# A change to a kernel

A Trainium2 kernel in raw Bass. Each change is traced through the code before it is run; then its result is given, and at the end why.

## The inputs

The reference program's inputs, by name, type and shape:

~~~text
x: float32 [128, 32, 128]
ctx_1024: float32 [128, 257, 128]
mask_1x1xSxS2_ik0: int32 [1, 1, 32, 257]
L0_xattn_Wq: float32 [128, 128]
L0_xattn_bq: float32 [128]
L0_xattn_Wk: float32 [128, 128]
L0_xattn_bk: float32 [128]
L0_xattn_Wv: float32 [128, 128]
L0_xattn_bv: float32 [128]
L0_xattn_Wo: float32 [128, 128]
L0_xattn_bo: float32 [128]
L0_attn_u_w: float32 [128, 384]
L0_attn_u_b: float32 [384]
L0_attn_v_w: float32 [128, 384]
L0_attn_v_b: float32 [384]
L0_attn_o_w: float32 [384, 128]
L0_attn_o_b: float32 [128]
L0_attn_pos_w: float32 [1, 64]
L0_attn_pos_b: float32 [64]
L0_attn_lw0: float32 [64, 64]
L0_attn_lb0: float32 [64]
L0_attn_lw1: float32 [64, 64]
L0_attn_lb1: float32 [64]
L0_attn_lw2: float32 [64, 64]
L0_attn_lb2: float32 [64]
L0_attn_out_w: float32 [64, 384]
L0_attn_out_b: float32 [384]
L0_ffn_gate_weight: float32 [8, 128]
L0_ffn_w_gate: float32 [8, 64, 128]
L0_ffn_w_up: float32 [8, 64, 128]
L0_ffn_w_down: float32 [8, 128, 64]
L0_ffn_ws_gate: float32 [128, 128]
L0_ffn_ws_up: float32 [128, 128]
L0_ffn_ws_down: float32 [128, 128]
L1_xattn_Wq: float32 [128, 128]
L1_xattn_bq: float32 [128]
L1_xattn_Wk: float32 [128, 128]
L1_xattn_bk: float32 [128]
L1_attn_W_in: float32 [512, 128]
L1_attn_conv_w: float32 [256, 1, 4]
L1_attn_conv_b: float32 [256]
L1_attn_W_x: float32 [33, 256]
L1_attn_W_dt: float32 [256, 1]
L1_attn_b_dt: float32 [256]
L1_attn_A_log: float32 [16]
L1_attn_D_param: float32 [256]
L1_attn_W_out: float32 [128, 256]
L1_attn_ln_g: float32 [256]
L1_attn_ln_b: float32 [256]
L1_ffn_P_w: float32 [64, 128]
L1_ffn_U1: float32 [12, 64]
L1_ffn_U2: float32 [12, 64]
L1_ffn_U3: float32 [12, 64]
L1_ffn_W1: float32 [12, 128, 128]
L1_ffn_W2: float32 [12, 128, 128]
L1_ffn_b2: float32 [12, 128]
~~~

## The kernel

This version passes the check below. Parts that the changes do not touch are left out, as marked.

~~~python
import numpy as np
from contextlib import ExitStack
import concourse.bass as bass
import concourse.mybir as mybir
F32 = mybir.dt.float32
BF16 = mybir.dt.bfloat16
I32 = mybir.dt.int32
ALU = mybir.AluOpType
ACT = mybir.ActivationFunctionType
AX = mybir.AxisListType
P = 128
NB, S, D = 128, 32, 128
S2 = 257
BT = P // S
T = NB // BT
BANK = 512
EPS = 1e-5
XH, XD = 16, 8
CH = 4
# ... lines 20 to 24 left out
    def sem(name):
        g.sems.append(nc.alloc_semaphore(f"{prefix}_{name}"))
        return g.sems[-1]
# ... lines 28 to 33 left out
    def sb(name, shape, dt=F32):
        return ctx.enter_context(nc.sbuf_tensor(f"{prefix}_{name}", shape, dt))
# ... lines 36 to 40 left out
        sem = sem_maker(nc, g, "ld")
        x_in, stats_done = sem("x_in"), sem("stats_done")
        block = ctx.enter_context(nc.Block())
        @block.sync
        def _(sp):
            sp.dma_start(g.x[:, :, :], g.dram["x"].rearrange("(t b) s d -> (b s) t d", b=BT)).then_inc(x_in, 16)
            sp.dma_start(g.ident[:, :], g.dram["c_ident"]).then_inc(x_in, 16)
            sp.wait_ge(x_in, 32)
        @block.vector
        def _(dve):
            dve.wait_ge(x_in, 32)
            with dve.Fori(0, T) as t:
                nc.vector.bn_stats(g.bn[:, t, :], g.x[:, t, :]).then_inc(stats_done, 1)
            dve.wait_ge(stats_done, T)
def norm_coefficients(nc, g, act, dve, step, w, width=D):
# ... lines 56 to 73 left out
def stage_cross0(nc, g):
    scale = 1.0 / float(np.sqrt(XD))
    with ExitStack() as ctx:
        sem = sem_maker(nc, g, "x0")
        sb, ps = tensor_makers(nc, ctx, "x0")
        w_qkv = sb("w_qkv", [P, 3, D])
        w_o = sb("w_o", [P, D])
        w_om = sb("w_om", [P, CH, D])
        cols = sb("cols", [P, 3])
# ... lines 83 to 92 left out
        ctx_t = [sb(f"ctx_t{p}", [P, BT * S2]) for p in range(2)]
# ... lines 94 to 97 left out
        kT = [sb(f"kT{p}", [P, BT * S2]) for p in range(2)]
# ... lines 99 to 108 left out
        ctx_last = sb("ctx_last", [P, BT, CH])
        rsum_b = sb("rsum_b", [P, BT * CH, S])
        lnw = sb("lnw", [P, 4, T])
# ... lines 112 to 114 left out
        m_ps = ps("m_ps", [P, BANK])
        w_in, mask_in = sem("w_in"), sem("mask_in")
        ctx_in = [sem(f"ctx_in{p}") for p in range(2)]
        one_ready = sem("one_ready")
        prep_dve, prep_pe, ln_step = sem("prep_dve"), sem("prep_pe"), sem("ln_step")
        xn_ready, xnT_psum, xnT_sb = sem("xn_ready"), sem("xnT_psum"), sem("xnT_sb")
        qT_psum, q_sb, qblk_sb = sem("qT_psum"), sem("q_sb"), sem("qblk_sb")
        k_psum, k_sb = sem("k_psum"), sem("k_sb")
        tails_psum, tails_sb = sem("tails_psum"), sem("tails_sb")
        v_psum, v_sb = sem("v_psum"), sem("v_sb")
# ... lines 125 to 128 left out
        ctx_last_sb, rsum_b_sb = sem("ctx_last_sb"), sem("rsum_b_sb")
        o_done, o_sb, on_sb = sem("o_done"), sem("o_sb"), sem("on_sb")
        biased = sem("biased")
        out_psum, x_sb, stats_sb = sem("out_psum"), sem("x_sb"), sem("stats_sb")
        block = ctx.enter_context(nc.Block())
# ... lines 134 to 146 left out
            def load(t, p):
                sp.dma_start(ctx_t[p][:, :].rearrange("d (b k) -> d b k", b=BT),
                             g.dram["ctxT"][bass.ds(t * BT, BT)].rearrange("b d k -> d b k")).then_inc(ctx_in[p], 16)
# ... lines 150 to 199 left out
        def _(pe):
            mm, tr = nc.tensor.matmul, nc.tensor.transpose
            def fill_xnT(t):
                pe.wait_ge(xn_ready, t + 1)
                tr(m_ps[:, 0:P], xn[:, :], g.ident[:, :]).then_inc(xnT_psum, 1)
            def fill_qT(t):
                pe.wait_ge(xnT_sb, t + 1)
# ... lines 207 to 225 stand in the diff
                    ins = mm(m_ps[:, j * D:(j + 1) * D], ctx_t[p][:, b * S2 + k * P:b * S2 + k * P + P],
                             w_qkv[:, 2, :], start=True, stop=True)
                ins.then_inc(v_psum, 1)
# ... lines 229 to 235 stand in the diff
                    mm(s_ps[u % 2][:, j, 0:S2], qblk[p][:, c * P:(c + 1) * P], kT[p][:, b * S2:(b + 1) * S2],
# ... lines 237 to 248 left out
                ins.then_inc(pT_psum, 1)
# ... lines 250 to 255 stand in the diff
                    for j in range(2):
# ... lines 257 to 279 left out
            def tile(t, p, prev, nxt):
                for u in range(UN):
# ... lines 282 to 289 left out
                        turn(t, p, u - 1)
# ... lines 291 to 296 stand in the diff
                            fill_ptail(1 - p)
                    if u == 1 and prev:
# ... lines 299 to 303 left out
                    if u == 3:
                        if prev:
# ... lines 306 to 311 stand in the diff
                        pe.wait_ge(q_sb, t + 2)
                        fill_k(t + 1, 1 - p, 0)
# ... lines 314 to 320 stand in the diff
            pe.wait_ge(prep_dve, 8)
            mm(m_ps[:, 0:D], bv_b[:, :], w_o[:, :], start=True, stop=True).then_inc(prep_pe, 1)
# ... lines 323 to 332 stand in the diff
            with pe.Fori(0, T // 2 - 1) as i:
# ... lines 334 to 364 left out
            def tile(t, p, prev, nxt):
                for u in range(UN):
                    exps(t, p, u)
                    if u == 1 and prev:
                        copy_o(t - 1)
                    if u in (4, 5) and nxt:
                        copy_k(t + 1, 1 - p, u - 4)
                    if u in (6, 7) and nxt:
                        copy_v(t + 1, 1 - p, u - 6)
# ... lines 374 to 386 left out
        def _(dve):
            vec = nc.vector
            def norm(t):
                vec.tensor_scalar(xn[:, :], g.x[:, t, :], g.rstd[:, bass.ds(t, 1)], g.shift[:, bass.ds(t, 1)],
                                  ALU.mult, ALU.add).then_inc(xn_ready, 1)
# ... lines 392 to 394 left out
            def copy_q(t):
                if not (isinstance(t, int) and t == 0):
                    dve.wait_ge(qblk_sb, t)
                dve.wait_ge(qT_psum, t + 1)
# ... lines 399 to 407 stand in the diff
                dve.wait_ge(scores_psum, t * UN + u + 1)
                vec.tensor_reduce(neg_max[p][:, 2 * u:2 * u + 2], s_ps[u % 2][:, :, 0:S2], AX.X, ALU.max,
# ... lines 410 to 436 left out
            def tile(t, p, prev, nxt):
                if nxt:
                    norm(t + 1)
                for u in range(UN):
# ... lines 441 to 452 left out
                            recip(t - 1, 1 - p)
                    if u == 2 and prev:
# ... lines 455 to 469 stand in the diff
            vec.tensor_tensor(w_om[:, :, :], w_o[:, :].unsqueeze(1).to_broadcast([P, CH, D]),
                              headmask[:, :].unsqueeze(2).to_broadcast([P, CH, D]), ALU.mult).then_inc(prep_dve, 1)
# ... lines 472 to 480 left out
# ... lines 481 to 486 stand in the diff
            with dve.Fori(0, T // 2 - 1) as i:
# ... lines 488 to 497 left out
def split_row(vec, dve, done, base, src, masks, work, out):
    hi, rest, f = work
    n = [base]
    def run(ins):
        ins.then_inc(done, 1)
        n[0] += 1
        dve.wait_ge(done, n[0])
    run(vec.tensor_copy(hi, src))
    run(vec.tensor_tensor(rest, src, hi, ALU.subtract))
    run(vec.tensor_scalar(f, hi, masks[:, 0:1], None, ALU.mult))
    run(vec.tensor_copy(hi, rest))
    run(vec.tensor_tensor(rest, rest, hi, ALU.subtract))
    run(vec.scalar_tensor_tensor(f, hi, masks[:, 1:2], f, ALU.mult, ALU.add))
    run(vec.tensor_copy(hi, rest))
    run(vec.scalar_tensor_tensor(f, hi, masks[:, 2:3], f, ALU.mult, ALU.add))
    run(vec.tensor_copy(out, f))
    return n[0]
E1 = 3 * D
R0 = 64
CB = E1 // P
SRMS_EPS = 1e-8
GAMMA = 0.99
def stage_mixer0(nc, g):
    with ExitStack() as ctx:
        sem = sem_maker(nc, g, "m0")
        sb, ps = tensor_makers(nc, ctx, "m0")
        w_uv = sb("w_uv", [P, 2, E1])
# ... lines 525 to 533 stand in the diff
# ... lines 534 to 543 left out
        lnw = sb("lnw", [P, 4, T])
# ... lines 545 to 548 left out
        gated, gT = sb("gated", [P, E1]), sb("gT", [P, E1])
        m_ps = ps("m_ps", [P, BANK])
        t_ps = ps("t_ps", [P, BANK])
        uv_ps = [ps(f"uv_ps{n}", [P, BANK]) for n in range(2)]
        f_ps = [ps(f"f_ps{n}", [P, BANK]) for n in range(3)]
        y_ps = ps("y_ps", [P, BANK])
        w_in, line, ln_step, ready, bias_step = sem("w_in"), sem("line"), sem("ln_step"), sem("ready"), sem("bias_step")
        xn_ready, xnT_psum, xnT_sb = sem("xn_ready"), sem("xnT_psum"), sem("xnT_sb")
# ... lines 557 to 562 stand in the diff
            return g.dram[name].rearrange("(a n) -> a n", a=1)
        @block.sync
        def _(sp):
            def load(dst, src):
                sp.dma_start(dst, src).then_inc(w_in, 16)
            load(w_uv[:, 0, :], g.dram["L0_attn_u_w"])
            load(w_uv[:, 1, :], g.dram["L0_attn_v_w"])
# ... lines 570 to 576 stand in the diff
            load(cdft[:, :, :], g.dram["c_cdft"])
            load(pos[:, :], g.dram["c_pos"])
            load(pos_w[:, 0, :], g.dram["L0_attn_pos_w"])
            load(pos_w[:, 1, :], row("L0_attn_pos_b"))
            for n in range(3):
                load(lw[:, n, :], g.dram[f"L0_attn_lw{n}"])
            load(lb[:, :, :].rearrange("a n r -> a (n r)"), g.dram["c_lb"])
            load(out_w[:, :], g.dram["L0_attn_out_w"])
            load(out_b[:, :], row("L0_attn_out_b"))
        ROUND = 8
        @block.tensor
# ... lines 588 to 594 stand in the diff
                width = R0 if n < 4 else E1
# ... lines 596 to 598 left out
                mm(m_ps[0:S, 0:width], ones1[:, 0:S], bias, start=False, stop=True).then_inc(line, 1)
# ... lines 600 to 606 left out
            pe.wait_ge(bias_step, 9)
            def turn_xn(t):
                pe.wait_ge(xn_ready, t + 1)
                tr(m_ps[:, 0:P], xn[:, :], g.ident[:, :]).then_inc(xnT_psum, 1)
            def uv(t):
# ... lines 612 to 618 stand in the diff
# ... lines 619 to 631 left out
# ... lines 632 to 639 stand in the diff
                if nxt:
                    turn_xn(t + 1)
                transform(t)
                if nxt:
                    pe.wait_ge(u_sb, t + 1)
                    uv(t + 1)
                if prev:
                    if nxt:
                        pe.wait_ge(xnT_sb, t + 2)
                    project(t - 1)
                back(t)
                turn_gated(t)
# ... lines 652 to 662 left out
        def _(act):
# ... lines 664 to 673 left out
            def copy_gT(t):
                act.wait_ge(gT_psum, t + 1)
                nc.scalar.activation(gT[:, :], t_ps[:, 0:E1], ACT.Copy).then_inc(gT_sb, 1)
# ... lines 677 to 683 left out
# ... lines 684 to 694 stand in the diff
                dve.wait_ge(line, k + 3)
                vec.tensor_scalar(rr[:, n, 1:2], rr[:, n, 0:1], SRMS_EPS, None, ALU.add).then_inc(line, 1)
# ... lines 697 to 703 left out
            vec.tensor_copy(coef[:, :], m_ps[0:S, 0:E1]).then_inc(line, 1)
            dve.wait_ge(line, 4 * ROUND + 3)
            for n in range(3):
# ... lines 707 to 713 stand in the diff
# ... lines 714 to 716 left out
            def products(t):
                dve.wait_ge(sums_psum, t + 1)
                for n in range(3):
                    vec.tensor_tensor(prod[:, n, :], f_ps[n][:, 0:E1], mult[:, n, :], ALU.mult).then_inc(prod_sb, 1)
            def gate(t, p):
                dve.wait_ge(y_psum, t + 1)
# ... lines 723 to 728 stand in the diff
            def tile(t, p, prev, nxt):
                if nxt:
                    copy_xnT(t + 1)
                products(t)
                if nxt and not (isinstance(t, int) and t == T - 2):
                    norm(t + 2)
                if prev:
                    add_out(t - 1)
                gate(t, p)
# ... lines 738 to 750 left out
GT = 4
NG = T // GT
TOK = GT * P
NE, EI = 8, 64
RC = NE * EI // P
# ... lines 756 to 774 left out
    run(vec.tensor_copy(parts[0], hi), last=False)
    run(vec.tensor_tensor(rest, value, hi, ALU.subtract))
    run(vec.tensor_copy(hi, rest))
    run(vec.tensor_copy(parts[1], hi), last=False)
    run(vec.tensor_tensor(parts[2], rest, hi, ALU.subtract))
def stage_experts0(nc, g):
    with ExitStack() as ctx:
        sem = sem_maker(nc, g, "e0")
# ... lines 783 to 789 stand in the diff
        scores = sb("scores", [P, GT, NE + 8 - TOP0])
        r = {"sorted": sb("sorted", [P, GT, 8]), "taken": sb("taken", [P, GT, 8]),
             "marked": sb("marked", [P, GT, NE + 8 - TOP0]), "sel": sb("sel", [P, GT, NE])[:, :, :]}
# ... lines 793 to 799 stand in the diff
        g_ps = [ps(f"g_ps{p}", [P, BANK]) for p in range(2)]
        u_ps = [ps(f"u_ps{p}", [P, BANK]) for p in range(2)]
        w_ps = [ps(f"w_ps{p}", [P, BANK]) for p in range(2)]
        o_ps = ps("o_ps", [P, BANK])
        w_in, ln_step, pads = sem("w_in"), sem("ln_step"), sem("pads")
        xn_ready, xT_psum, xT_sb = sem("xn_ready"), sem("xT_psum"), sem("xT_sb")
        logits_psum, scores_sb, route = sem("logits_psum"), sem("scores_sb"), sem("route")
        wT_psum, wT_sb = sem("wT_psum"), sem("wT_sb")
# ... lines 808 to 810 left out
        N_LOADS = 5
        ROUTE_STEPS = 2 * GT + 13
        block = ctx.enter_context(nc.Block())
        @block.sync
        def _(sp):
            sp.dma_start(w_g[:, :, :].rearrange("p h n -> p (h n)"), g.dram["L0_gate_T"]).then_inc(w_in, 16)
            sp.dma_start(w_u[:, :, :].rearrange("p h n -> p (h n)"), g.dram["L0_up_T"]).then_inc(w_in, 16)
            sp.dma_start(w_d[:, :, :], g.dram["L0_down_T"].rearrange("(h p) n -> p h n", p=P)).then_inc(w_in, 16)
            sp.dma_start(w_r[:, :], g.dram["L0_ffn_gate_weight_T"]).then_inc(w_in, 16)
            sp.dma_start(spread[:, :, :].rearrange("r h n -> r (h n)"), g.dram["c_spread0"]).then_inc(w_in, 16)
# ... lines 821 to 901 left out
        def _(dve):
# ... lines 903 to 911 left out
            def routing(n):
# ... lines 913 to 928 left out
# ... lines 929 to 935 stand in the diff
                wait(dve, down, n * HC + h - 1)
                first = vec.tensor_tensor(hid[b][:, :], gate[b][:, :], u_ps[b][:, :], ALU.mult)
                if h < RC:
                    first.then_inc(mid_sb, 1)
                    dve.wait_ge(mid_sb, n * RC + h + 1)
                    vec.tensor_tensor(hid[b][:, :], hid[b][:, :], w_ps[b][:, :], ALU.mult).then_inc(hid_sb, 1)
# ... lines 942 to 950 left out
            def group(n, p, prev, nxt):
                for h in range(HC):
# ... lines 953 to 962 left out
                    if nxt and h == 4:
# ... lines 964 to 971 stand in the diff
# ... lines 972 to 991 left out
def stage_cross1(nc, g):
    inv = 1.0 / 32.0
    with ExitStack() as ctx:
        sem = sem_maker(nc, g, "x1")
        sb, ps = tensor_makers(nc, ctx, "x1")
        w_q, w_k = sb("w_q", [P, D]), sb("w_k", [P, D])
        cols = sb("cols", [P, 2])
        lnw = sb("lnw", [P, 4, T])
        ctx_t = [sb(f"ctx_t{p}", [P, BT, S2]) for p in range(2)]
# ... lines 1001 to 1012 left out
        w_in, ln_step = sem("w_in"), sem("ln_step")
        ctxT_in, ctx_in = ([sem(f"{n}{p}") for p in range(2)] for n in ("ctxT_in", "ctx_in"))
        xn_ready, xT_psum, xT_sb, q_psum, q_sb = (sem(n) for n in ("xn_ready", "xT_psum", "xT_sb", "q_psum", "q_sb"))
# ... lines 1016 to 1018 left out
        block = ctx.enter_context(nc.Block())
        W_LOADS = 4
# ... lines 1021 to 1095 left out
        def _(act):
            def step(t, p):
                o = 1 - p
                if inside(t + 2):
                    act.wait_ge(q_psum, t + 3)
                    nc.scalar.activation(qT[p][:, :], q_ps[:, 0:P], ACT.Identity, bias=cols[:, 0:1]).then_inc(q_sb, 1)
                if inside(t + 3):
                    act.wait_ge(xT_psum, t + 4)
                    nc.scalar.activation(xnT[o][:, :], x_ps[:, 0:P], ACT.Copy).then_inc(xT_sb, 1)
                if inside(t):
                    act.wait_ge(bias_sb, t + 1)
                    nc.scalar.activation(probs[p][:, :], s_ps[p][:, 0:S2], ACT.Exp, scale=inv, bias=bias[:, p:p + 1],
                                         accum_out=sums[:, p:p + 1]).then_inc(exp_sb, 1)
            norm_coefficients(nc, g, act, None, ln_step, lnw)
            act.wait_ge(w_in, 16 * W_LOADS)
            pipeline(act, step, 3, 0)
# ... lines 1112 to 1149 left out
DI, NS, TAPS = 256, 16, 4
DB = DI // P
# ... lines 1152 to 1156 left out
LN_Q = 4
def stage_scan1(nc, g):
    with ExitStack() as ctx:
        sb = tensor_makers(nc, ctx, "sc")[0]
# ... lines 1161 to 1166 left out
def scan_inputs(nc, g, uz, dt, xd):
    with ExitStack() as ctx:
        sem = sem_maker(nc, g, "si")
        sb, ps = tensor_makers(nc, ctx, "si")
        w_in_T = sb("w_in_T", [P, 2 * DI])
        taps = sb("taps", [P, TAPS, DI])
        w_c = sb("w_c", [P, TAPS, DI])
# ... lines 1174 to 1181 stand in the diff
        u = [sb(f"u{p}", [P, 2 * DI]) for p in range(2)]
        uT = [sb(f"uT{p}", [P, DI]) for p in range(2)]
# ... lines 1184 to 1190 stand in the diff
        block = ctx.enter_context(nc.Block())
        W_LOADS = 7
# ... lines 1193 to 1207 stand in the diff
            def step(t, p):
                if inside(t + 2):
                    pe.wait_ge(xn_ready, t + 3)
                    wait(pe, xT_sb, t + 2)
                    tr(x_ps[:, 0:P], xn[p % 2][:, :], g.ident[:, :]).then_inc(xT_psum, 1)
                if inside(t + 1):
                    pe.wait_ge(xT_sb, t + 2)
                    wait(pe, u_sb, t)
                    out = c_ps[(p + 1) % 2]
# ... lines 1217 to 1223 stand in the diff
                    pe.wait_ge(u_sb, t + 1)
# ... lines 1225 to 1228 left out
                if inside(t - 1):
                    pe.wait_ge(uT_sb, t)
                    wait(pe, xd_sb, t - 1)
# ... lines 1232 to 1238 stand in the diff
            def step(t, p):
# ... lines 1240 to 1242 left out
                    nc.scalar.activation(u[(p + 1) % 2][:, :], c_ps[(p + 1) % 2][:, :], ACT.Silu).then_inc(u_sb, 1)
# ... lines 1244 to 1249 stand in the diff
            for q in range(LN_Q):
# ... lines 1251 to 1261 left out
        def _(pool):
            def keep(t, p):
                pool.wait_ge(u_sb, t + 1)
                pool.sem_inc(waited, 1)
                nc.gpsimd.tensor_copy(uz[:, t, :], u[p][:, :]).then_inc(uz_sb, 1)
            with pool.Fori(0, T // 2) as i:
                keep(i * 2, 0)
                keep(i * 2 + 1, 1)
            pool.wait_ge(uz_sb, T)
        @block.vector
        def _(dve):
            vec = nc.vector
            def step(t, p):
                if inside(t + 3):
                    wait(dve, xT_psum, t + 2)
                    vec.tensor_scalar(xn[(p + 1) % 2][:, :], g.x[:, t + 3, :], g.rstd[:, bass.ds(t + 3, 1)],
                                      g.shift[:, bass.ds(t + 3, 1)], ALU.mult, ALU.add).then_inc(xn_ready, 1)
                if inside(t):
                    dve.wait_ge(uT_psum, t + 1)
                    vec.tensor_copy(uT[p % 2][:, :], u_ps[:, 0:DI]).then_inc(uT_sb, 1)
                if inside(t - 1):
                    dve.wait_ge(xd_psum, t)
                    vec.tensor_copy(xd[:, t - 1, :], d_ps[:, 0:XW]).then_inc(xd_sb, 1)
# ... lines 1285 to 1300 stand in the diff
                dve.wait_ge(ln_sb, q + 1)
                vec.scalar_tensor_tensor(dt[:, s, :], dt[:, s, :], 0.0, soft[:, s, :], ALU.max, ALU.add).then_inc(soft_sb, 1)
                dve.wait_ge(soft_sb, q + 1)
                vec.tensor_scalar(dt[:, s, :], dt[:, s, :], 1e-4, 10.0, ALU.max, ALU.min).then_inc(clip_sb, 1)
            dve.wait_ge(clip_sb, LN_Q)
def scan_states(nc, g, uz, dt, xd):
    with ExitStack() as ctx:
        sem = sem_maker(nc, g, "ss")
        sb, ps = tensor_makers(nc, ctx, "ss")
# ... lines 1310 to 1321 left out
        block = ctx.enter_context(nc.Block())
        @block.sync
        def _(sp):
            sp.dma_start(a[:, :], g.dram["L1_attn_A_log"].rearrange("(a n) -> a n", a=1).to_broadcast([P, NS])).then_inc(a_in, 16)
        @block.gpsimd
        def _(pool):
# ... lines 1328 to 1332 left out
            def add(t, p, q):
# ... lines 1334 to 1475 left out
        def _(pe):
            def unit(t, p, q):
                pe.wait_ge(h_sb, t * NQ + q + 1)
                pe.wait_ge(diag_sb, t * NQ + q + 1)
                if q == 0:
                    wait(pe, y_sb, t - 1)
                for m in range(NH):
                    ins = nc.tensor.matmul(y_ps[p][:, 0:DI], diag[q][:, m, :], h[q][:, m, :],
                                           start=(q == 0 and m == 0), stop=(q == NQ - 1 and m == NH - 1))
                ins.then_inc(y_psum, 1)
            for t in range(2):
                for q in range(NQ):
                    unit(t, t, q)
            with pe.Fori(1, T // 2) as i:
                for p in range(2):
                    for q in range(NQ):
                        unit(i * 2 + p, p, q)
# ... lines 1493 to 1495 left out
        sem = sem_maker(nc, g, "so")
        sb, ps = tensor_makers(nc, ctx, "so")
        ln_g, ln_b, d_p = sb("ln_g", [P, DI]), sb("ln_b", [P, DI]), sb("d_p", [P, DI])
        w_o = sb("w_o", [P, DB, D])
        lnw = sb("lnw", [P, 4, T])
# ... lines 1501 to 1505 left out
        w_in, stats, ln_step = sem("w_in"), sem("stats"), sem("ln_step")
        du_sb, skip_sb, yn_sb, mul_sb, add_sb, v_sb = (sem(n) for n in ("du_sb", "skip_sb", "yn_sb", "mul_sb", "add_sb", "v_sb"))
        vT_psum, vT_sb, o_psum, x_sb, moments = (sem(n) for n in ("vT_psum", "vT_sb", "o_psum", "x_sb", "moments"))
        block = ctx.enter_context(nc.Block())
        W_LOADS = 4
# ... lines 1511 to 1513 left out
        def _(sp):
            for dst, name in ((ln_g, "ln_g"), (ln_b, "ln_b"), (d_p, "D_param")):
                row = g.dram[f"L1_attn_{name}"].rearrange("(a n) -> a n", a=1)
                sp.dma_start(dst[:, :], row.to_broadcast([P, DI])).then_inc(w_in, 16)
            sp.dma_start(w_o[:, :, :], g.dram["L1_attn_W_out_T"].rearrange("(c p) n -> p c n", p=P)).then_inc(w_in, 16)
        @block.gpsimd
        def _(pool):
            def skips(n, p):
                wait(pool, add_sb, n - 1)
                nc.gpsimd.tensor_tensor(skip[p][:, :, :], uz[:, bass.ds(n * LN_Q, LN_Q), 0:DI], every(d_p), ALU.mult).then_inc(du_sb, 1)
                pool.wait_ge(du_sb, n + 1)
                nc.gpsimd.tensor_tensor(skip[p][:, :, :], skip[p][:, :, :], every(ln_b), ALU.add).then_inc(skip_sb, 1)
            pool.wait_ge(w_in, 16 * W_LOADS)
            skips(0, 0)
            skips(1, 1)
            with pool.Fori(1, NGS // 2) as i:
                skips(i * 2, 0)
                skips(i * 2 + 1, 1)
# ... lines 1532 to 1571 left out
        def _(act):
            norm_coefficients(nc, g, act, None, ln_step, lnw, DI)
            def copy(n, p):
                act.wait_ge(vT_psum, n + 1)
                for b in range(2):
                    nc.scalar.activation(vT[p][:, b, :], t_ps[:, b, :], ACT.Copy).then_inc(vT_sb, 1)
            with act.Fori(0, NGS // 2) as i:
                copy(i * 2, 0)
                copy(i * 2 + 1, 1)
# ... lines 1581 to 1610 left out
ME, MA = 12, 64
NR, TOP1 = 3, 3
MC = 2 * ME
def stage_experts1(nc, g):
    with ExitStack() as ctx:
        sem = sem_maker(nc, g, "e1")
# ... lines 1617 to 1624 stand in the diff
        xaT = sb("xaT", [MA, TOK])
# ... lines 1626 to 1629 left out
        ez, total, weight = sb("ez", [P, rows, ME]), sb("total", [P, rows]), sb("weight", [P, GT, NR, ME])
# ... lines 1631 to 1637 stand in the diff
        w_ps = [ps(f"w_ps{p}", [P, BANK]) for p in range(2)]
        h_ps, y_ps, o_ps = ps("h_ps", [P, BANK]), ps("y_ps", [P, BANK]), ps("o_ps", [P, BANK])
        w_in, ln_step, ready = sem("w_in"), sem("ln_step"), sem("ready")
        xn_ready, xT_psum, xT_sb, xa_psum, xa_sb = (sem(n) for n in ("xn_ready", "xT_psum", "xT_sb", "xa_psum", "xa_sb"))
        z_psum, route, exp_sb, waited = (sem(n) for n in ("z_psum", "route", "exp_sb", "waited"))
# ... lines 1643 to 1649 stand in the diff
        @block.sync
# ... lines 1651 to 1661 stand in the diff
            sp.wait_ge(x_out, 16 * NG)
        @block.tensor
        def _(pe):
            mm, tr = nc.tensor.matmul, nc.tensor.transpose
            def turn_x(n):
                pe.wait_ge(xn_ready, n * GT + GT)
# ... lines 1668 to 1685 left out
            def spread_weight(n, p, j):
# ... lines 1687 to 1694 stand in the diff
                if j == 0:
                    wait(pe, h_sb, n)
                mm([h_ps, y_ps][j // ME][:, :], w[:, j, :], scaled[j % 2][:, :], start=(j == 0),
                   stop=(j == ME - 1 or j == MC - 1)).then_inc(product, 1)
            def bias(n, p):
                wait(pe, y_sb, n)
                mm(y_ps[:, :], b2[:, :], w3T[p][:, :], start=True, stop=False).then_inc(b2_done, 1)
# ... lines 1702 to 1766 left out
        def _(dve):
# ... lines 1768 to 1803 left out
# ... lines 1804 to 1810 stand in the diff
                    dve.wait_ge(h_sb, n + 1)
                wait(dve, product, n * MC + j - 1)
                src = xnT[p] if j < ME else hT
                vec.tensor_tensor(scaled[j % 2][:, :], src[:, :], w_ps[j % 2][:, :], ALU.mult).then_inc(scaled_sb, 1)
            def add_out(n):
                dve.wait_ge(o_psum, n + 1)
                xs = g.x[:, bass.ds(n * GT, GT), :]
                vec.tensor_tensor(xs, xs, o_ps[:, :].rearrange("p (k d) -> p k d", k=GT), ALU.add).then_inc(x_sb, 1)
            def group(n, p, prev, nxt):
                for j in range(MC):
# ... lines 1821 to 1829 left out
                    if nxt and j == 15:
# ... lines 1831 to 1841 stand in the diff
# ... lines 1842 to 1851 left out
def build(nc, dram, out):
    with ExitStack() as ctx:
        g = Ctx()
        g.dram = dram
        g.out = out
        g.sems = []
        g.x_mid = nc.dram_tensor("x_mid", (NB, S, D), F32).ap()
        sb = tensor_makers(nc, ctx, "all")[0]
        g.x = sb("x", [P, T, D])
        g.bn = sb("bn", [P, T, 6])
# ... lines 1862 to 1875 left out
def shape_constants():
# ... lines 1877 to 1890 left out
    mults = three(re, re + im, im - re, 1.0) * GAMMA ** np.arange(S)
# ... lines 1892 to 1904 stand in the diff
        "c_headmask16": (p[:, None] // XD == np.arange(XH)).astype(np.float32),
# ... lines 1906 to 1908 left out
def kernel(**inputs):
# ... lines 1910 to 1931 left out
    dram = {k: nc.dram_tensor(k, v.shape, mybir.dt.from_np(v.dtype), kind="ExternalInput").ap()
# ... lines 1933 to 1936 left out
~~~

## The check

Each version is built for the chip and then run in the instruction-level simulator with its race detector on. The run must end, and the outputs must be finite and agree with the reference within bounds. A version can fail by a data race, a semaphore race, a deadlock, NaN or inf, wrong values, a read of memory that it has not written, or a refusal by the build. The simulator fills memory that was never written with NaN and refuses most reads of bytes that still belong to an earlier tile.

## Change 1, to the kernel above

~~~diff
--- before.py
+++ after.py
@@ -207,19 +207,18 @@
                 mm(m_ps[:, P:2 * P], w_qkv[:, 0, :], xnT[:, :], start=True, stop=True).then_inc(qT_psum, 1)
             def fill_k(t, p, n):
                 if n == 0:
-                    pe.wait_ge(ctx_in[p], (t - p) * 8 + 16)
+                    pe.wait_ge(tails_sb, t * 2 + 2)
                 else:
                     pe.wait_ge(k_sb, t * 2 + n)
                 mm(m_ps[:, :], w_qkv[:, 1, :], ctx_t[p][:, n * BANK:(n + 1) * BANK], start=True, stop=True).then_inc(k_psum, 1)
             def fill_tails(t, p):
+                pe.wait_ge(ctx_in[p], (t - p) * 8 + 16)
+                mm(m_ps[:, 2 * P:2 * P + BT], w_qkv[:, 1, :], ctx_t[p][:, 2 * BANK:BT * S2], start=True, stop=True)
+                pe.wait_ge(ctx_last_sb, t + 1)
+                mm(m_ps[0:BT * CH, 3 * P:4 * P], ctx_last[:, :, :], w_qkv[:, 2, :], start=True, stop=True).then_inc(tails_psum, 1)
+            def fill_v(t, p, n):
                 pe.wait_ge(k_sb, t * 2 + 2)
-                mm(m_ps[:, 0:BT], w_qkv[:, 1, :], ctx_t[p][:, 2 * BANK:BT * S2], start=True, stop=True)
-                pe.wait_ge(ctx_last_sb, t + 1)
-                mm(m_ps[0:BT * CH, P:2 * P], ctx_last[:, :, :], w_qkv[:, 2, :], start=True, stop=True).then_inc(tails_psum, 1)
-            def fill_v(t, p, n):
-                if n == 0:
-                    pe.wait_ge(tails_sb, t * 2 + 2)
-                else:
+                if n == 1:
                     pe.wait_ge(v_sb, t * 2 + 1)
                 for j in range(4):
                     b, k = 2 * n + j // 2, j % 2
@@ -229,7 +228,8 @@
             def scores(t, p, u):
                 if u == 0:
                     pe.wait_ge(qblk_sb, t + 1)
-                    pe.wait_ge(v_sb, t * 2 + 2)
+                    pe.wait_ge(tails_sb, t * 2 + 2)
+                    pe.wait_ge(k_sb, t * 2 + 2)
                 b = u // 2
                 for j in range(2):
                     c = b * CH + 2 * (u % 2) + j
@@ -250,6 +250,8 @@
             def attend(t, p, u):
                 pe.wait_ge(pT_sb, t * UN + u + 1)
                 b = u // 2
+                if u == 0:
+                    pe.wait_ge(v_sb, t * 2 + 2)
                 if u == 0 and not (isinstance(t, int) and t == 0):
                     pe.wait_ge(o_sb, t)
                 for k in range(2):
@@ -291,6 +293,7 @@
                     if u >= 2:
                         attend(t, p, u - 2)
                     if u == 0:
+                        pe.wait_ge(v_sb, t * 2 + 2)
                         if nxt:
                             fill_xnT(t + 1)
                         if prev:
@@ -306,6 +309,7 @@
                             fill_out(t - 1)
                         if nxt:
                             fill_qT(t + 1)
+                            fill_tails(t + 1, 1 - p)
                     if u == 4 and nxt:
                         if prev:
                             pe.wait_ge(x_sb, t)
@@ -314,7 +318,6 @@
                     if u == 5 and nxt:
                         fill_k(t + 1, 1 - p, 1)
                     if u == 6 and nxt:
-                        fill_tails(t + 1, 1 - p)
                         fill_v(t + 1, 1 - p, 0)
                     if u == 7 and nxt:
                         fill_v(t + 1, 1 - p, 1)
@@ -323,10 +326,10 @@
             pe.wait_ge(prep_dve, 9)
             fill_xnT(0)
             fill_qT(0)
+            fill_tails(0, 0)
             pe.wait_ge(q_sb, 1)
             fill_k(0, 0, 0)
             fill_k(0, 0, 1)
-            fill_tails(0, 0)
             fill_v(0, 0, 0)
             fill_v(0, 0, 1)
             tile(0, 0, False, True)
@@ -399,9 +402,9 @@
                 vec.tensor_scalar(qT[:, :], m_ps[:, P:2 * P], cols[:, 0:1], None, ALU.add).then_inc(q_sb, 1)
             def copy_tails(t, p):
                 dve.wait_ge(tails_psum, t + 1)
-                vec.tensor_scalar(kT[p][:, 2 * BANK:BT * S2], m_ps[:, 0:BT], cols[:, 1:2], None, ALU.add).then_inc(tails_sb, 1)
+                vec.tensor_scalar(kT[p][:, 2 * BANK:BT * S2], m_ps[:, 2 * P:2 * P + BT], cols[:, 1:2], None, ALU.add).then_inc(tails_sb, 1)
                 vec.tensor_tensor(v_tail[p][0:BT * CH, :].rearrange("r (c e) -> r c e", c=CH),
-                                  m_ps[0:BT * CH, P:2 * P].rearrange("r (c e) -> r c e", c=CH),
+                                  m_ps[0:BT * CH, 3 * P:4 * P].rearrange("r (c e) -> r c e", c=CH),
                                   tailmask[:, 1, :].unsqueeze(2).to_broadcast([BT * CH, CH, S]),
                                   ALU.mult).then_inc(tails_sb, 1)
             def maxes(t, p, u):
@@ -455,15 +458,14 @@
                         normalise(t - 1)
                     if u == 3:
                         if nxt and prev:
-                            dve.wait_ge(qT_psum, t + 2)
+                            dve.wait_ge(tails_psum, t + 2)
                         if prev:
                             add_out(t - 1)
                         if nxt:
                             copy_q(t + 1)
+                            copy_tails(t + 1, 1 - p)
                     if u == 5 and prev:
                         moments(t - 1)
-                    if u == 6 and nxt:
-                        copy_tails(t + 1, 1 - p)
             norm_coefficients(nc, g, None, dve, ln_step, lnw)
             dve.wait_ge(w_in, 16 * 12)
             vec.tensor_copy(bv_b[:, :], cols[:, 2:3].to_broadcast([P, P])).then_inc(prep_dve, 1)
@@ -481,6 +483,7 @@
             dve.wait_ge(prep_pe, 1)
             vec.tensor_tensor(out_bias[:, :], m_ps[:, 0:D], bo_b[:, :], ALU.add).then_inc(prep_dve, 1)
             copy_xnT(0)
+            dve.wait_ge(tails_psum, 1)
             copy_q(0)
             copy_tails(0, 0)
             tile(0, 0, False, True)
@@ -525,9 +528,9 @@
         w_o = sb("w_o", [P, CB, D])
         uvb3 = sb("uvb3", [3, 2 * E1])
         b_hi, b_rest, b_f = sb("b_hi", [3, 2 * E1], BF16), sb("b_rest", [3, 2 * E1]), sb("b_f", [3, 2 * E1])
-        uvb = sb("uvb", [3, 2 * E1], BF16)
-        ob = sb("ob", [1, D])
-        ones3, ones1 = sb("ones3", [3, P], BF16), sb("ones1", [1, P])
+        uvb = sb("uvb", [P, 2 * E1], BF16)
+        ob = sb("ob", [P, D])
+        ones, ones1 = sb("ones", [P, P], BF16), sb("ones1", [1, P])
         rowmask = sb("rowmask", [3, 3])
         dft = sb("dft", [P, 3, P])
         idft = sb("idft", [P, 3, P])
@@ -557,6 +560,7 @@
         uv_psum, v_sb, u_sb = sem("uv_psum"), sem("v_sb"), sem("u_sb")
         sums_psum, prod_sb, y_psum, gated_sb = sem("sums_psum"), sem("prod_sb"), sem("y_psum"), sem("gated_sb")
         gT_psum, gT_sb, out_psum, x_sb, stats_sb = sem("gT_psum"), sem("gT_sb"), sem("out_psum"), sem("x_sb"), sem("stats_sb")
+        biased = sem("biased")
         N_LOADS = 19
         block = ctx.enter_context(nc.Block())
         def row(name):
@@ -570,7 +574,7 @@
             load(w_o[:, :, :], g.dram["L0_attn_o_w"].rearrange("(c p) n -> p c n", p=P))
             load(uvb3[:, 0:E1], row("L0_attn_u_b").to_broadcast([3, E1]))
             load(uvb3[:, E1:2 * E1], row("L0_attn_v_b").to_broadcast([3, E1]))
-            load(ob[:, :], row("L0_attn_o_b"))
+            load(ob[:, :], row("L0_attn_o_b").to_broadcast([P, D]))
             load(rowmask[:, :], g.dram["c_rowmask"])
             load(dft[:, :, :], g.dram["c_dft"])
             load(idft[:, :, :], g.dram["c_idft"])
@@ -588,7 +592,7 @@
         def _(pe):
             mm, tr = nc.tensor.matmul, nc.tensor.transpose
             pe.wait_ge(w_in, 16 * N_LOADS)
-            pe.wait_ge(ready, 2)
+            pe.wait_ge(ready, 3)
             for n in range(5):
                 if n:
                     pe.wait_ge(line, n * ROUND)
@@ -612,7 +616,7 @@
                 pe.wait_ge(xnT_sb, t + 1)
                 for n in range(2):
                     mm(uv_ps[n][:, 0:E1], xnT[:, :], w_uv[:, n, :], start=True, stop=False)
-                    ins = mm(uv_ps[n][:, 0:E1], ones3[:, :], uvb[:, n * E1:(n + 1) * E1], start=False, stop=True)
+                    ins = mm(uv_ps[n][:, 0:E1], ones[:, :], uvb[:, n * E1:(n + 1) * E1], start=False, stop=True)
                 ins.then_inc(uv_psum, 1)
             def transform(t):
                 pe.wait_ge(v_sb, t + 1)
@@ -632,8 +636,8 @@
             def project(t):
                 pe.wait_ge(gT_sb, t + 1)
                 for c in range(CB):
-                    mm(m_ps[:, 0:D], gT[:, c * P:(c + 1) * P], w_o[:, c, :], start=(c == 0), stop=False)
-                mm(m_ps[:, 0:D], ones1[:, :], ob[:, :], start=False, stop=True).then_inc(out_psum, 1)
+                    ins = mm(m_ps[:, 0:D], gT[:, c * P:(c + 1) * P], w_o[:, c, :], start=(c == 0), stop=(c == CB - 1))
+                ins.then_inc(out_psum, 1)
             def tile(t, prev, nxt):
                 if prev and not (isinstance(t, int) and t == 1):
                     pe.wait_ge(x_sb, t - 1)
@@ -684,11 +688,18 @@
             silus(T - 1, 1)
             copy_gT(T - 2)
             copy_gT(T - 1)
+        @block.gpsimd
+        def _(pool):
+            pool.wait_ge(w_in, 16 * N_LOADS)
+            with pool.Fori(0, T) as t:
+                pool.wait_ge(xn_ready, t + 1)
+                nc.gpsimd.tensor_tensor(g.x[:, t, :], g.x[:, t, :], ob[:, :], ALU.add).then_inc(biased, 1)
         @block.vector
         def _(dve):
             vec = nc.vector
             vec.memset(ones1[:, :], 1.0).then_inc(ready, 1)
-            vec.memset(ones3[:, :], 1.0).then_inc(ready, 1)
+            vec.memset(ones[:, :], 1.0).then_inc(ready, 1)
+            vec.memset(uvb[:, :], 0.0).then_inc(ready, 1)
             norm_coefficients(nc, g, None, dve, ln_step, lnw)
             for n in range(4):
                 k = n * ROUND
@@ -707,7 +718,8 @@
                 ins = vec.tensor_copy(mult[:, n, :], f_ps[n][:, 0:E1])
             ins.then_inc(line, 1)
             dve.wait_ge(w_in, 16 * N_LOADS)
-            split_row(vec, dve, bias_step, 0, uvb3[:, :], rowmask, (b_hi[:, :], b_rest[:, :], b_f[:, :]), uvb[:, :])
+            dve.wait_ge(ready, 3)
+            split_row(vec, dve, bias_step, 0, uvb3[:, :], rowmask, (b_hi[:, :], b_rest[:, :], b_f[:, :]), uvb[0:3, :])
             def norm(t):
                 vec.tensor_scalar(xn[:, :], g.x[:, t, :], g.rstd[:, bass.ds(t, 1)], g.shift[:, bass.ds(t, 1)],
                                   ALU.mult, ALU.add).then_inc(xn_ready, 1)
@@ -723,6 +735,7 @@
                 vec.tensor_tensor(gated[:, :], u[p][:, :], y_ps[:, 0:E1], ALU.mult).then_inc(gated_sb, 1)
             def add_out(t):
                 dve.wait_ge(out_psum, t + 1)
+                dve.wait_ge(biased, t + 1)
                 vec.tensor_tensor(g.x[:, t, :], g.x[:, t, :], m_ps[:, 0:D], ALU.add).then_inc(x_sb, 1)
                 dve.wait_ge(x_sb, t + 1)
                 vec.bn_stats(g.bn[:, t, :], g.x[:, t, :]).then_inc(stats_sb, 1)
@@ -783,7 +796,7 @@
         sb, ps = tensor_makers(nc, ctx, "e0")
         w_g, w_u, w_d = sb("w_g", [P, HC, P]), sb("w_u", [P, HC, P]), sb("w_d", [P, HC, D])
         w_r = sb("w_r", [P, NE])
-        spread = sb("spread", [3 * NE, RC, P], BF16)
+        spread = sb("spread", [P, RC, P], BF16)
         lnw = sb("lnw", [P, 4, T])
         xn = sb("xn", [P, GT, D])
         xnT = [sb(f"xnT{p}", [P, TOK]) for p in range(2)]
@@ -793,7 +806,7 @@
         total, weight = sb("total", [P, GT]), sb("weight", [P, GT, NE])
         part_hi, part_rest = sb("part_hi", [P, GT, NE], BF16), sb("part_rest", [P, GT, NE])
         parts = sb("parts", [P, GT, 3 * NE])
-        weightT = [sb(f"weightT{p}", [3 * NE, TOK], BF16) for p in range(2)]
+        weightT = [sb(f"weightT{p}", [P, TOK], BF16) for p in range(2)]
         gate = [sb(f"gate{p}", [P, TOK]) for p in range(2)]
         hid = [sb(f"hid{p}", [P, TOK]) for p in range(2)]
         m_ps = ps("m_ps", [P, BANK])
@@ -929,7 +942,7 @@
                 assert done[0] == ROUTE_STEPS
             def copy_weights(n, p):
                 dve.wait_ge(wT_psum, n + 1)
-                vec.tensor_copy(weightT[p][:, :], m_ps[0:3 * NE, :]).then_inc(wT_sb, 1)
+                vec.tensor_copy(weightT[p][0:3 * NE, :], m_ps[0:3 * NE, :]).then_inc(wT_sb, 1)
             def hidden(n, p, h):
                 b = (p + h) % 2
                 dve.wait_ge(gate_sb, n * HC + h + 1)
@@ -964,8 +977,10 @@
                         copy_weights(n + 1, 1 - p)
             vec.memset(scores[:, :, NE:], PAD).then_inc(pads, 1)
             vec.memset(r["taken"][:, :, TOP0:], PAD).then_inc(pads, 1)
+            for p in range(2):
+                vec.memset(weightT[p][:, :], 0.0).then_inc(pads, 1)
             norm_coefficients(nc, g, None, dve, ln_step, lnw)
-            dve.wait_ge(pads, 2)
+            dve.wait_ge(pads, 4)
             norm(0)
             copy_xT(0, 0)
             routing(0)
@@ -1174,8 +1189,8 @@
         w_x = sb("w_x", [P, DB, XW])
         w_dt, b_dt = sb("w_dt", [P, DI]), sb("b_dt", [P, DI])
         cb3, c_rest, c_f = sb("cb3", [3, DI]), sb("c_rest", [3, DI]), sb("c_f", [3, DI])
-        c_hi, cb = sb("c_hi", [3, DI], BF16), sb("cb", [3, DI], BF16)
-        ones3, rowmask = sb("ones3", [3, P], BF16), sb("rowmask", [3, 3])
+        c_hi, cb = sb("c_hi", [3, DI], BF16), sb("cb", [P, DI], BF16)
+        ones, rowmask = sb("ones", [P, P], BF16), sb("rowmask", [3, 3])
         lnw = sb("lnw", [P, 4, T])
         xn = [sb(f"xn{p}", [P, D]) for p in range(2)]
         xnT = [sb(f"xnT{p}", [P, P]) for p in range(TAPS)]
@@ -1184,7 +1199,8 @@
         soft = sb("soft", [P, T, DI])
         x_ps, c_ps, u_ps, d_ps = (ps(n, [P, BANK]) for n in ("x_ps", "c_ps", "u_ps", "d_ps"))
         c_ps = [c_ps, ps("c_ps1", [P, BANK])]
-        x_in, w_in, stats, ln_step, prep = (sem(n) for n in ("x_in", "w_in", "stats", "ln_step", "prep"))
+        x_in = [sem(f"x_in{q}") for q in range(LN_Q)]
+        w_in, stats, ln_step, prep = (sem(n) for n in ("w_in", "stats", "ln_step", "prep"))
         xn_ready, xT_psum, xT_sb, conv_psum, u_sb = (sem(n) for n in ("xn_ready", "xT_psum", "xT_sb", "conv_psum", "u_sb"))
         uz_sb, uT_psum, uT_sb, xd_psum, xd_sb, dt_sb = (sem(n) for n in ("uz_sb", "uT_psum", "uT_sb", "xd_psum", "xd_sb", "dt_sb"))
         waited, abs_sb, exp_sb, ln_sb, soft_sb, clip_sb = (sem(n) for n in ("waited", "abs_sb", "exp_sb", "ln_sb", "soft_sb", "clip_sb"))
@@ -1193,15 +1209,9 @@
         QT = T // LN_Q
         @block.sync
         def _(sp):
-            sp.dma_start(g.x[:, :, :], g.x_mid).then_inc(x_in, 16)
-            sp.dma_start(w_in_T[:, :], g.dram["L1_attn_W_in_T"]).then_inc(w_in, 16)
-            sp.dma_start(taps[:, :, :].rearrange("p k e -> p (k e)"),
-                         g.dram["L1_conv_T"].to_broadcast([P, TAPS * DI])).then_inc(w_in, 16)
-            sp.dma_start(w_x[:, :, :], g.dram["L1_attn_W_x_T"].rearrange("(c p) n -> p c n", p=P)).then_inc(w_in, 16)
-            sp.dma_start(w_dt[:, :], g.dram["L1_attn_W_dt_T"].to_broadcast([P, DI])).then_inc(w_in, 16)
-            sp.dma_start(b_dt[:, :], g.dram["L1_attn_b_dt"].rearrange("(a n) -> a n", a=1).to_broadcast([P, DI])).then_inc(w_in, 16)
-            sp.dma_start(cb3[:, :], g.dram["L1_attn_conv_b"].rearrange("(a n) -> a n", a=1).to_broadcast([3, DI])).then_inc(w_in, 16)
-            sp.dma_start(rowmask[:, :], g.dram["c_rowmask"]).then_inc(w_in, 16)
+            for q in range(LN_Q):
+                t = slice(q * QT, (q + 1) * QT)
+                sp.dma_start(g.x[:, t, :], g.x_mid[:, t, :]).then_inc(x_in[q], 16)
         @block.tensor
         def _(pe):
             mm, tr = nc.tensor.matmul, nc.tensor.transpose
@@ -1217,7 +1227,7 @@
                     for j in range(TAPS):
                         if inside(t + 1 - j):
                             mm(out[:, 0:DI], xnT[(p + 1 - j) % TAPS][:, :], w_c[:, TAPS - 1 - j, :], start=(j == 0), stop=False)
-                    mm(out[:, 0:DI], ones3[:, :], cb[:, :], start=False, stop=True)
+                    mm(out[:, 0:DI], ones[:, :], cb[:, :], start=False, stop=True)
                     mm(out[:, DI:2 * DI], xnT[(p + 1) % TAPS][:, :], w_in_T[:, DI:2 * DI], start=True, stop=True)\
                       .then_inc(conv_psum, 1)
                 if inside(t):
@@ -1232,7 +1242,7 @@
                     for c in range(DB):
                         ins = mm(d_ps[:, 0:XW], uT[(p + 1) % 2][:, c * P:(c + 1) * P], w_x[:, c, :], start=(c == 0), stop=(c == DB - 1))
                     ins.then_inc(xd_psum, 1)
-            pe.wait_ge(prep, TAPS + 1 + 9)
+            pe.wait_ge(prep, TAPS + 2 + 9)
             pipeline(pe, step, 2, 1, TAPS)
         @block.scalar
         def _(act):
@@ -1244,6 +1254,14 @@
                 if inside(t + 2):
                     act.wait_ge(xT_psum, t + 3)
                     nc.scalar.activation(xnT[(p + 2) % TAPS][:, :], x_ps[:, 0:P], ACT.Copy).then_inc(xT_sb, 1)
+            nc.scalar.dma_start(w_in_T[:, :], g.dram["L1_attn_W_in_T"]).then_inc(w_in, 16)
+            nc.scalar.dma_start(taps[:, :, :].rearrange("p k e -> p (k e)"),
+                         g.dram["L1_conv_T"].to_broadcast([P, TAPS * DI])).then_inc(w_in, 16)
+            nc.scalar.dma_start(w_x[:, :, :], g.dram["L1_attn_W_x_T"].rearrange("(c p) n -> p c n", p=P)).then_inc(w_in, 16)
+            nc.scalar.dma_start(w_dt[:, :], g.dram["L1_attn_W_dt_T"].to_broadcast([P, DI])).then_inc(w_in, 16)
+            nc.scalar.dma_start(b_dt[:, :], g.dram["L1_attn_b_dt"].rearrange("(a n) -> a n", a=1).to_broadcast([P, DI])).then_inc(w_in, 16)
+            nc.scalar.dma_start(cb3[:, :], g.dram["L1_attn_conv_b"].rearrange("(a n) -> a n", a=1).to_broadcast([3, DI])).then_inc(w_in, 16)
+            nc.scalar.dma_start(rowmask[:, :], g.dram["c_rowmask"]).then_inc(w_in, 16)
             norm_coefficients(nc, g, act, None, ln_step, lnw)
             pipeline(act, step, 2, 1, TAPS)
             act.wait_ge(dt_sb, T)
@@ -1285,16 +1303,19 @@
                     dve.wait_ge(xd_sb, t)
                     vec.scalar_tensor_tensor(dt[:, t - 1, :], w_dt[:, :], xd[:, t - 1, 0:1], b_dt[:, :],
                                              ALU.mult, ALU.add).then_inc(dt_sb, 1)
-            dve.wait_ge(x_in, 16)
-            with dve.Fori(0, T) as t:
-                vec.bn_stats(g.bn[:, t, :], g.x[:, t, :]).then_inc(stats, 1)
-            dve.wait_ge(stats, T)
-            norm_coefficients(nc, g, None, dve, ln_step, lnw)
+            vec.memset(ones[:, :], 1.0).then_inc(prep, 1)
+            vec.memset(cb[:, :], 0.0).then_inc(prep, 1)
             dve.wait_ge(w_in, 16 * W_LOADS)
             for k in range(TAPS):
                 vec.tensor_tensor(w_c[:, k, :], w_in_T[:, 0:DI], taps[:, k, :], ALU.mult).then_inc(prep, 1)
-            vec.memset(ones3[:, :], 1.0).then_inc(prep, 1)
-            split_row(vec, dve, prep, TAPS + 1, cb3[:, :], rowmask, (c_hi[:, :], c_rest[:, :], c_f[:, :]), cb[:, :])
+            dve.wait_ge(prep, 2)
+            split_row(vec, dve, prep, TAPS + 2, cb3[:, :], rowmask, (c_hi[:, :], c_rest[:, :], c_f[:, :]), cb[0:3, :])
+            for q in range(LN_Q):
+                dve.wait_ge(x_in[q], 16)
+                with dve.Fori(q * QT, (q + 1) * QT) as t:
+                    vec.bn_stats(g.bn[:, t, :], g.x[:, t, :]).then_inc(stats, 1)
+            dve.wait_ge(stats, T)
+            norm_coefficients(nc, g, None, dve, ln_step, lnw)
             pipeline(dve, step, 3, 1, TAPS)
             for q in range(LN_Q):
                 s = slice(q * QT, (q + 1) * QT)
@@ -1617,8 +1638,8 @@
         sb, ps = tensor_makers(nc, ctx, "e1")
         w_a, w_z = sb("w_a", [P, MA]), sb("w_z", [MA, NR * ME])
         w = sb("w", [P, MC, P])
-        b2 = sb("b2", [ME, D])
-        spread = sb("spread", [100, ME, P], BF16)
+        b2 = sb("b2", [P, D])
+        spread = sb("spread", [P, MC, P], BF16)
         lnw = sb("lnw", [P, 4, T])
         xn = sb("xn", [P, GT, D])
         xnT = [sb(f"xnT{p}", [P, TOK]) for p in range(2)]
@@ -1631,7 +1652,7 @@
         part_hi, part_rest = sb("part_hi", [P, GT, 2, ME], BF16), sb("part_rest", [P, GT, 2, ME])
         parts = sb("parts", [P, GT, 2, 64])
         wT = [sb(f"wT{p}", [P, TOK], BF16) for p in range(2)]
-        w3T = [sb(f"w3T{p}", [ME, TOK]) for p in range(2)]
+        w3T = [sb(f"w3T{p}", [P, TOK]) for p in range(2)]
         scaled = [sb(f"scaled{p}", [P, TOK]) for p in range(2)]
         hT, yT = sb("hT", [P, TOK]), sb("yT", [P, TOK])
         m_ps, n_ps = ps("m_ps", [P, BANK]), ps("n_ps", [P, BANK])
@@ -1643,7 +1664,7 @@
         wT_psum, wT_sb = sem("wT_psum"), sem("wT_sb")
         w_psum, scaled_sb, product, h_sb, y_sb = (sem(n) for n in ("w_psum", "scaled_sb", "product", "h_sb", "y_sb"))
         b2_done, o_psum, x_sb, x_out = (sem(n) for n in ("b2_done", "o_psum", "x_sb", "x_out"))
-        W_LOADS = 7
+        W_LOADS = 6
         TOP_STEPS = 2 * rows + 3
         ROUTE_STEPS = TOP_STEPS + 1 + 4 + 6
         block = ctx.enter_context(nc.Block())
@@ -1651,11 +1672,11 @@
         def _(sp):
             sp.dma_start(w_a[:, :], g.dram["L1_ffn_P_w_T"]).then_inc(w_in, 16)
             sp.dma_start(w_z[:, :], g.dram["L1_U_T"]).then_inc(w_in, 16)
-            sp.dma_start(spread[0:3 * ME, :, :].rearrange("r e n -> r (e n)"), g.dram["c_spread1"]).then_inc(w_in, 16)
-            sp.dma_start(spread[64:64 + 3 * ME, :, :].rearrange("r e n -> r (e n)"), g.dram["c_spread1"]).then_inc(w_in, 16)
+            sp.dma_start(spread[:, :, :].rearrange("r e n -> r (e n)"), g.dram["c_spread1"]).then_inc(w_in, 16)
             sp.dma_start(w[:, 0:ME, :], g.dram["L1_W1_T"]).then_inc(w_in, 16)
             sp.dma_start(w[:, ME:MC, :], g.dram["L1_W2_T"]).then_inc(w_in, 16)
-            sp.dma_start(b2[:, :], g.dram["L1_ffn_b2"]).then_inc(w_in, 16)
+            sp.wait_ge(ready, 1)
+            sp.dma_start(b2[0:ME, :], g.dram["L1_ffn_b2"]).then_inc(w_in, 16)
             with sp.Fori(0, NG) as n:
                 sp.wait_ge(x_sb, n + 1)
                 sp.dma_start(g.out[:, bass.ds(n * GT, GT), :], g.x[:, bass.ds(n * GT, GT), :]).then_inc(x_out, 16)
@@ -1687,8 +1708,7 @@
                 if j == 0:
                     pe.wait_ge(wT_sb, n * 2 + 2)
                 wait(pe, scaled_sb, n * MC + j - 1)
-                q = 64 * (j // ME)
-                mm(w_ps[j % 2][:, :], spread[q:q + 3 * ME, j % ME, :], wT[p][q:q + 3 * ME, :], start=True, stop=True)\
+                mm(w_ps[j % 2][:, :], spread[:, j, :], wT[p][:, :], start=True, stop=True)\
                   .then_inc(w_psum, 1)
             def expert(n, j):
                 pe.wait_ge(scaled_sb, n * MC + j + 1)
@@ -1804,7 +1824,7 @@
             def copy_weights(n, p):
                 dve.wait_ge(wT_psum, n + 1)
                 vec.tensor_copy(wT[p][:, :], m_ps[:, :]).then_inc(wT_sb, 1)
-                vec.tensor_copy(w3T[p][:, :], n_ps[0:ME, :]).then_inc(wT_sb, 1)
+                vec.tensor_copy(w3T[p][0:ME, :], n_ps[0:ME, :]).then_inc(wT_sb, 1)
             def scale(n, p, j):
                 dve.wait_ge(w_psum, n * MC + j + 1)
                 if j == ME:
@@ -1831,11 +1851,13 @@
                         routing_weights(n + 1)
                     if nxt and j == 20:
                         copy_weights(n + 1, 1 - p)
+            for rows128 in (b2, w3T[0], w3T[1]):
+                vec.memset(rows128[:, :], 0.0).then_inc(ready, 1)
             vec.memset(z[:, :, ME:], PAD).then_inc(ready, 1)
             vec.memset(r["taken"][:, :, TOP1:], PAD).then_inc(ready, 1)
             vec.memset(parts[:, :, :, :], 0.0).then_inc(ready, 1)
             norm_coefficients(nc, g, None, dve, ln_step, lnw)
-            dve.wait_ge(ready, 3)
+            dve.wait_ge(ready, 6)
             norm(0)
             copy_xT(0, 0)
             routing_top(0)
@@ -1892,13 +1914,17 @@
     backs = three(re + im, -re, im, -0.5) / S
     eye = np.eye(BT)
     bfloat16 = np.dtype("bfloat16")
+    spread0, spread1 = np.zeros((P, RC * P)), np.zeros((P, MC * P))
+    spread0[0:3 * NE] = np.tile(np.repeat(np.eye(NE), EI, axis=1), (3, 1))
+    for n in range(2):
+        spread1[64 * n:64 * n + 3 * ME, n * ME * P:(n + 1) * ME * P] = np.tile(np.repeat(np.eye(ME), P, axis=1), (3, 1))
     return {
         "c_dft": np.einsum("ab,mkn->anmbk", eye, sums).reshape(P, 3, P).astype(np.float32),
         "c_idft": np.einsum("ab,mkn->akmbn", eye, backs).reshape(P, 3, P).astype(np.float32),
         "c_cdft": np.tile(mults.transpose(2, 0, 1)[:, :, None, :], (1, 1, BT, 1)).reshape(S, 3, P).astype(np.float32),
         "c_pos": np.arange(S, dtype=np.float32)[None, :],
-        "c_spread0": np.tile(np.repeat(np.eye(NE), EI, axis=1), (3, 1)).astype(bfloat16),
-        "c_spread1": np.tile(np.repeat(np.eye(ME), P, axis=1), (3, 1)).astype(bfloat16),
+        "c_spread0": spread0.astype(bfloat16),
+        "c_spread1": spread1.astype(bfloat16),
         "c_rowmask": np.eye(3, dtype=np.float32),
         "c_ident": np.eye(P, dtype=np.float32),
         "c_headmask": (p[:, None] // XD % CH == np.arange(CH)).astype(np.float32),
~~~

### Trace

**1. Hunks in order.**
- cross0, PE: `fill_k`, n == 0, waits `tails_sb` in place of `ctx_in`. `fill_tails` writes `m_ps` columns 256:260 and 384:512 and waits `ctx_in` and `ctx_last_sb`. `fill_v` n == 0 waits `k_sb`. `scores` waits `tails_sb` and `k_sb`, and `attend` waits `v_sb`. Tile u == 0 gains a `v_sb` wait. `fill_tails` moves from u == 6 to u == 3, and before `fill_k` in the prologue.
- cross0, DVE: `copy_tails` reads the new columns and moves to u == 3. The `prev` wait becomes `tails_psum`. The prologue gains `tails_psum >= 1`.
- mixer0: `uvb`, `ones` and `ob` go to 128 rows. The bias matmul in `project` goes, and a gpsimd loop with `biased` takes its place. `ready` becomes 3.
- experts0: `spread` and `weightT` get 128 rows, and `pads` becomes 4.
- scan_inputs: `cb` and `ones` get 128 rows, `x_in` becomes four semaphores, the weight loads move to the scalar queue, and `prep` becomes TAPS + 2 + 9.
- experts1: `spread`, `b2` and `w3T` get 128 rows, `W_LOADS` becomes 6, and `ready` becomes 6.
- Constants: `c_spread0` and `c_spread1` are padded with zeros.

**2. cross0 prologue.** PE: `fill_xnT(0)`, `fill_qT(0)`, `fill_tails(0, 0)`, then `q_sb >= 1`, then `fill_k(0,0,0)` at `tails_sb >= 2`. DVE: `copy_xnT(0)`, `dve.wait_ge(tails_psum, 1)`, `copy_q(0)`, `copy_tails(0, 0)`. q and both tails lie in one bank, `m_ps`, 512 fp32 columns wide. The added wait keeps DVE out until the last tails matmul has completed, and `copy_tails` gives `tails_sb` 2 before `fill_k` overwrites the whole bank. `tails_psum` rises on the second matmul only, and matmuls complete in program order, so the first is covered too.

**3. Middle trip, t = 2, p = 0.** PE at u == 3: `fill_out(1)`, `fill_qT(3)`, `fill_tails(3, 1)`. The last waits `ctx_in[1] >= (3-1)*8+16 = 32`, the second load into slot 1, and `ctx_last_sb >= 4`. `tails_psum` becomes 4. DVE at u == 3 waits `tails_psum >= t + 2 = 4`, then runs `add_out(1)`, `copy_q(3)` and `copy_tails(3, 1)`. No PE write to `m_ps` remains open while DVE reads. At u == 4 PE waits `x_sb`, `q_sb >= 4` and, in `fill_k(3, 1, 0)`, `tails_sb >= 8`; four pairs of `copy_tails` make 8. The counts agree.

**4. First trip, `tile(0, 0, False, True)`.** Here prev is False and nxt is True. PE at u == 3 runs:
`fill_qT(t + 1)`
`fill_tails(t + 1, 1 - p)`
The first ends with `mm(m_ps[:, P:2 * P], ...).then_inc(qT_psum, 1)`, raising `qT_psum` to 2. The second waits `ctx_in[1] >= 16`, then issues `mm(m_ps[:, 2 * P:2 * P + BT], ...)`, waits `ctx_last_sb >= 2`, and issues the write to `m_ps[0:BT * CH, 3 * P:4 * P]`.

DVE at u == 3: does the new wait hold it back? It reads `if nxt and prev: dve.wait_ge(tails_psum, t + 2)`. With prev False it is skipped. `add_out` is skipped as well. `copy_q(1)` waits `qblk_sb >= 1` and `qT_psum >= 2`, then reads `m_ps[:, P:2 * P]`.

So DVE reads columns 128:256 of the bank on all four quadrants after `qT_psum` 2, while PE writes columns 256:260 of the same bank on all four quadrants, with nothing between. Does anything on PE wait for `q_sb >= 2` first? `pe.wait_ge(q_sb, t + 2)` stands at u == 4, after `fill_tails`. `ctx_in[1]` is raised by a DMA that does not depend on `copy_q(1)`. `ctx_last_sb` has its writer in lines left out, but it stands after the first tails matmul and so cannot order that one.

Disjoint columns do not help: the Trainium skill, on the PSUM page, says a TensorE write and a VectorE read in one bank and quadrant collide whichever bytes they touch, and that the chip neither arbitrates nor stalls.

**5. Was the old code free of this?** Before, PE's next write to `m_ps` after `fill_qT(1)` was `fill_k(1, 1, 0)`, behind `pe.wait_ge(q_sb, t + 2)`, that is `q_sb >= 2`, which `copy_q(1)` raises. That order is what moving `fill_tails` breaks for t = 0. Step 3 covers tiles with prev True, and the last tile has no nxt.

**6. Other cross0 moves.** Could `copy_tails(t + 1)` overwrite a live `kT[1-p]` or `v_tail[1-p]`? In the printed lines it follows `tails_psum`, which PE raises after the previous tile's scores; its attends 6 and 7 belong to the turns at u 0 and 1, partly unseen. `fill_xnT(t+1)` at u == 0 is behind `v_sb >= t*2+2`, so the v copies have left `m_ps`. `scores` at t = 0 needs `tails_sb` 2 and `k_sb` 2, both produced in the prologue.

**7. mixer0.** Gpsimd adds `ob` to `g.x[:, t, :]` after `xn_ready >= t + 1`, so norm(t) has finished reading, and `add_out(t)` waits `biased >= t + 1`. All operands are in SBUF, which GpSimd may use. `w_in >= 16 * 19` covers `ob`. `uvb` is zeroed on all rows, DVE waits `ready >= 3`, and `split_row` writes `uvb[0:3]`; PE waits `bias_step >= 9`. Rows 3 to 127 contribute 1 times 0. `project` closes its group at `stop=(c == CB - 1)`.

**8. experts0.** Both `weightT` buffers are zeroed and counted (`pads` 4) before `copy_weights` writes rows 0:24. `spread0` is (128, 512), matching RC * P = 4 * 128. The matmul that reads them is left out.

**9. scan_inputs.** Increments of `prep`: 2 memsets, 4 `w_c`, 9 split steps, total 15 = TAPS + 2 + 9. `split_row` starts from base 6, correct. Seven loads on the scalar queue match `W_LOADS = 7`. Each quarter of `g.x` has its own semaphore, so no wait can be met by another quarter's DMA. `stats >= T` still precedes the coefficients.

**10. experts1.** The loads are `w_a`, `w_z`, `spread`, two halves of `w`, and `b2`: 6. `b2` is loaded after `ready >= 1`, and the first memset in the loop is `b2`. `ready` totals 3 + 3 = 6. `spread1` is (128, 3072) = MC * P; for j = 12 the rows 64:100 are live, matching the old q = 64. `parts` is zeroed, so all rows of `wT` are finite. The growth in bytes per partition is about 3 KiB for `spread`, and the stage total cannot be formed.

**11. Forecast.** One fault stands: in the first tile of cross0, `copy_q(1)` reads `m_ps` while `fill_tails(1, 1)` writes the same bank, unordered on every schedule because the only guard is under `nxt and prev`. It lies in the first compute stage and precedes everything else. The race detector is expected to name a PSUM conflict there. The remaining doubt is whether it works by bank or by bytes.

Verdict before the run: it fails with a data race (chance of passing: 9 in 100).

### Result

The version failed with a data race.

~~~text
PsumBankConflict: PSUM bank conflict (core 0): DVE READ(x0_m_ps) and the earlier PE WRITE(x0_m_ps) both use PSUM bank 7, partitions 0-31, and nothing orders them: the earlier instruction is PE instruction #54 and engine DVE is only synchronized with PE instructions through #53.
Prior Instruction I-303 :  PE Matmult wait:S[x0_ctx_in1]>=16 out=[dt.float32@x0_m_ps_set+256:[[512, 128], [1, 4]]] in=[dt.float32@x0_ctx_t1_set+1024:[[1028, 128], [1, 4]], dt.float32@x0_w_qkv_set+128:[[384, 128], [1, 128]]] start_tensor_calc=True stop_tensor_calc=True tile_size=(128, 128) tile_position=(0, 0) 
Current Instruction I-1227 : DVE TensorScalarPtr wait:S[x0_qT_psum]>=2 out=[dt.float32@x0_qT_set:[[128, 128], [1, 128]]] in=[dt.float32@x0_m_ps_set+128:[[512, 128], [1, 128]], dt.float32@x0_cols_set:[[3, 128], [1, 1]]] op0=AluOpType.add reverse0=False op1=AluOpType.bypass reverse1=False apply_transpose=False is_tensor_scalar_addr=False is_scalar_tensor_tensor=False is_tensor_tensor_scan=False negate_second_output=False  update:S[x0_q_sb]++1
~~~

## Trying a fix

Step 4 found it: PE #54 is the first matmul of `fill_tails(1, 1)`, at `m_ps+256`; the DVE read at `m_ps+128` is `copy_q(1)`. Its wait, `qT_psum>=2`, reaches only #53, the matmul of `fill_qT(1)`. The `tails_psum` wait must depend on `nxt` alone.

~~~diff
--- before.py
+++ after.py
@@ -458,5 +458,5 @@
                         normalise(t - 1)
                     if u == 3:
-                        if nxt and prev:
+                        if nxt:
                             dve.wait_ge(tails_psum, t + 2)
                         if prev:
~~~

At t = 0 DVE now waits for `tails_psum` 2, raised by the second tails matmul, so both tails writes precede `copy_q(1)`. PE's next write, `fill_k(1, 1, 0)`, needs `q_sb` 2 and `tails_sb` 4, which follow. A deadlock would need the writer of `ctx_last` to depend on this DVE step, which is unlikely, since middle tiles wait likewise. Later stages have yet to run with the change; their printed counts agree, and the space total remains unseen. Chance of passing: 88 in 100.

The patched version passed the check.

The run confirms that with `if nxt:` the check, race detector included, passes; no chip ran it. The patch cures the fault and keeps the change. Another place, not tried, is PE: in place of the patch, a wait on `q_sb` before `fill_tails`, for that tile alone, since later tiles' `copy_q` waits for the tails. The forecast's view of the writer of `ctx_last` rested on left-out lines.

## Why change 1 failed

The rule is on the PSUM page of the Trainium skill: two engines in one bank and quadrant have to be ordered, even on disjoint columns. Before the change `pe.wait_ge(q_sb, t + 2)` gave that order, since it stood ahead of PE's next write to `m_ps`. By that page an overlap on the chip raises `PSUM_COLLISION` and colliding reads mostly return wrong data, so a run there would be spoiled whenever the two accesses coincide.

The trace in hindsight. Step 4 decided it, and step 5 named the `q_sb` wait that had protected the earlier code.

Step 11's doubt, "whether it works by bank or by bytes", is settled: the checker objected by bank and partitions to accesses on disjoint columns.

Steps 6 and 8 left parts open on left-out lines; the patched version settles them for the simulator only. Step 10 left the space total unformed; the failing version already got past the build.

To carry over. When a PSUM write is moved ahead of another engine's read in the same bank and quadrant, check that the new guard also runs in the peeled tiles, where flags such as `prev` can be False; disjoint columns do not order the pair.
